# A change to a kernel

A Trainium2 kernel in raw Bass. Each change is traced through the code before it is run; then its result is given, and at the end why.

## The inputs

The reference program's inputs, by name, type and shape:

~~~text
x: float32 [625, 1024]
src: int32 [10625]
dst: int32 [10625]
edge_type_8: int32 [10625]
edge_weight: float32 [10625]
L0_gnn_W: float32 [1024, 1024]
L0_mix_Wq: float32 [1024, 1024]
L0_mix_Wk: float32 [1024, 1024]
L0_mix_Wv: float32 [1024, 1024]
L0_mix_proj: float32 [1024, 256]
L0_ffn_router_w: float32 [1024, 16]
L0_ffn_router_b: float32 [16]
L0_ffn_w_gate: float32 [16, 1024, 1408]
L0_ffn_w_up: float32 [16, 1024, 1408]
L0_ffn_w_down: float32 [16, 1408, 1024]
L0_ffn_sw_gate: float32 [1024, 1408]
L0_ffn_sw_up: float32 [1024, 1408]
L0_ffn_sw_down: float32 [1408, 1024]
L1_gnn_weight: float32 [8, 1024, 1024]
L1_gnn_root: float32 [1024, 1024]
L1_gnn_bias: float32 [1024]
L1_gnn_w_gate: float32 [2048, 1024]
L1_gnn_b_gate: float32 [1024]
L1_mix_Wqkv: float32 [1024, 3072]
L1_mix_bqkv: float32 [3072]
L1_mix_Wout: float32 [1024, 1024]
L1_mix_bout: float32 [1024]
L1_mix_omega: float32 [64, 256]
L1_ffn_w_router: float32 [1024, 8]
L1_ffn_w1: float32 [8, 1024, 64]
L1_ffn_w3: float32 [8, 1024, 64]
L1_ffn_w2: float32 [8, 64, 1024]
L1_ffn_ws1: float32 [1024, 64]
L1_ffn_ws3: float32 [1024, 64]
L1_ffn_ws2: float32 [64, 1024]
~~~

## The kernel

This version passes the check below. Parts that the changes do not touch are left out, as marked.

~~~python
import concourse.bass as bass
from concourse import mybir
ALU = mybir.AluOpType
ACT = mybir.ActivationFunctionType
F32 = mybir.dt.float32
F32R = mybir.dt.float32r
BF16 = mybir.dt.bfloat16
I32 = mybir.dt.int32
U32 = mybir.dt.uint32
U16 = mybir.dt.uint16
I16 = mybir.dt.int16
AX = mybir.AxisListType.X
N, D, T, TP = 625, 1024, 5, 125
NT, H = 628, 314
KD = D // 128
EC = 85
# ... lines 17 to 22 stand in the diff
FB = F0 // 128
NF1 = 5
EPS = 1e-5
SLAB = 212800
# ... lines 27 to 32 stand in the diff
    def __init__(self, nc, name, step=1):
        self.name, self.sem, self.step, self.n, self.at = name, nc.alloc_semaphore(name), step, 0, {}
    def up(self, *keys):
        self.n += self.step
        for k in keys:
            self.at[k] = self.n
        return self.sem, self.step
class Quiet:
# ... lines 41 to 45 left out
    def snap(self, *a, **k):
        return 0
# ... lines 48 to 50 left out
    def wait_ge(self, sig, *key):
        v = sig.n if not key else sig.at.get(key[0], 0) if self.counting else sig.at[key[0]]
        if v > self.had.get(sig.name, 0):
            self.e.wait_ge(sig.sem, v)
            self.had[sig.name] = v
class Banks:
    def __init__(self, nc):
        self.ps = nc.alloc_psum_tensor("ps", [128, 8, 512], F32)
# ... lines 59 to 61 left out
        self.next, self.held, self.group, self.need, self.outs = 0, set(), {}, {}, {}
        self.last = [None] * 8
    def count(self):
        n = [0] * 8
        for key, got in self.group.items():
# ... lines 67 to 71 left out
    def take(self, key, n=1, wide=1):
        got, at = [], self.next
# ... lines 74 to 82 left out
        self.next = at
# ... lines 84 to 87 left out
        self.group[key] = got
        return got
    def before(self, key, i=None):
        return self.need[key][i] if i is not None else [x for y in self.need[key] for x in y]
    def out(self, key, i=0, tag=None):
        self.outs.setdefault((key, i), []).append(tag)
        return self.emptied[self.group[key][i]].sem, 1
    def done(self, key, i=0, tag=None):
        return self.emptied[self.group[key][i]], (key, i, tag)
    def empty(self, key, i=0):
        return self.emptied[self.group[key][i]], ("all", key, i)
    def one(self, b, rows=128, a=0, n=512):
        return self.ps[0:rows, b, a:a + n]
    def two(self, b, rows=slice(0, 128)):
        return self.ps[rows, b:b + 2, 0:H]
# ... lines 103 to 107 left out
    def __init__(self, key, src, n, region, keep=None, pool=False, raw=None):
        self.key, self.src, self.n, self.region, self.keep, self.pool, self.raw = key, src, n, region, keep, pool, raw
class Weights:
    def __init__(self, m):
        self.m, self.all, self.of = m, [], {}
    def add(self, key, src, n, region, **how):
        self.of[key] = len(self.all)
        self.all.append(Chunk(key, src, n, region, **how))
    def place(self, raws, rings):
        for r in range(4):
            mine = [c for c in self.all if c.region == r]
            was, held, slot, i = {}, {}, 0, 0
# ... lines 120 to 133 left out
    def due(self, key, done, ahead=None):
        i = self.of[key]
        r = self.all[i].region
        end = min(i + (ahead or len(self.rings[r])), len(self.all))
# ... lines 138 to 142 left out
        self.nc, self.base, self.size = nc, (nc.sbuf_base + 31) // 32 * 32, size
        nc.alloc_sbuf_tensor("slab", [128, size // 4], F32)
    def at(self, name, off, n, dt=F32):
        assert off % 32 == 0 and off + n * (2 if dt in (BF16, U16, I16) else 4) <= self.size, (name, off, n)
        return self.nc.alloc_sbuf_tensor_at(name, [128, n], dt, offset=self.base + off)[:, :]
def mm(e, out, l, r, start, stop):
    return e.matmul(out, l, r, start=start, stop=stop, skip_group_check=True)
# ... lines 150 to 155 left out
def tt(e, out, x, y, op):
    return e.tensor_tensor(out, x, y, op)
def ts(e, out, x, s1, s2, op0, op1=None):
    return e.tensor_scalar(out, x, s1, s2, op0) if op1 is None else e.tensor_scalar(out, x, s1, s2, op0, op1)
def stt(e, out, x, s, y, op0, op1):
    return e.scalar_tensor_tensor(out=out, in0=x, scalar=s, in1=y, op0=op0, op1=op1)
def lo_of(e, lo, src, hi):
    return e.tensor_tensor(lo, src, hi.bitcast(F32), ALU.subtract)
def rows(ap, k):
    return ap.rearrange("p (t d) -> p t d", t=k)
def two(ap):
    return ap.rearrange("p (i n) -> p i n", i=2)
def W2(a, lo, hi, half):
    return a[lo * 128:hi * 128, half * 512:(half + 1) * 512].rearrange("(k p) c -> p k c", p=128)
class Program:
    def __init__(self, nc, a, out):
        self.nc, self.a, self.out = nc, a, out
# ... lines 173 to 179 stand in the diff
        self.ei = nc.dram_tensor("scr_ei", (E0 * C0 + 2 * N, D), F32).ap()
        self.eo = nc.dram_tensor("scr_eo", (E0 * C0, D), F32).ap()
        self.ps = Banks(nc)
# ... lines 183 to 185 left out
        for f0, n in self.width.items():
            for f in range(f0, f0 + n):
# ... lines 188 to 197 stand in the diff
        self.oR1 = o; o += 2 * 5120 * 4
        self.oR2 = o; o += 2 * 5024 * 4 + 64
# ... lines 200 to 205 left out
        def at(name, off, n, dt=F32):
            m[name] = M.at(name, off, n, dt)
        def pair(name, off, n):
            at(name + "_h", off, n, F32R)
            at(name + "_l", off + (n * 4 + 31) // 32 * 32, n, F32R)
        R1, R2, R3, U, W = self.oR1, self.oR2, self.oR3, self.oU, self.oW
# ... lines 212 to 229 left out
        pair("proj", U, 2048)
        pair("xk", R3, 2048)
        pair("g", R3, 2048)
        pair("gq", U, 2048)
        pair("kv0", R3, 2048)
        pair("kf", R3 + 16384, 1280)
# ... lines 236 to 253 stand in the diff
        at("y", R1, T * D)
        for i, n in enumerate(("s1", "s2")):
            pair(n, R1 + 20480 + i * 8000, 4 * S2)
            at(n, R1 + 20480 + i * 8000 + 4000, 4 * S2)
        pair("s5", R1 + 36480, 4 * TP)
# ... lines 259 to 262 left out
        places = {("B11", 0): W + 16384, ("B11", 1): W + 20480, ("T1", 0): W + 24576, ("T1", 1): W, ("T2", 0): W + 4096, ("T2", 1): W + 8192,
# ... lines 264 to 333 left out
        at("self", U + 7680, NF1 * 128)
        o = [self.oS]
        def small(name, n, dt=F32):
            at(name, o[0], n, dt)
            o[0] += (n * (2 if dt == BF16 else 4) + 31) // 32 * 32
# ... lines 339 to 345 stand in the diff
        small("ones", 128, F32R)
        small("trib", 128, BF16)
        small("oneb", 128, BF16)
# ... lines 349 to 353 left out
        B = o[0]
        small("et1", 1280)
# ... lines 356 to 366 stand in the diff
        S1 = o[0]
        for n in ("srcf", "dstf", "typf", "w", "bk", "blk"):
            small(n, EC)
        small("dat", EC * 4)
        small("gblk", NG)
# ... lines 372 to 404 left out
    def s(self, name):
        if name not in self.sigs:
            self.sigs[name] = Sig(self.nc, name)
        return self.sigs[name]
    def landed(self, name):
        name = "landed_" + RAWS.get(name, name)
        if name not in self.sigs:
            self.sigs[name] = Sig(self.nc, name, 16)
        return self.sigs[name]
    def weights(self):
        a, m = self.a, self.m
        W = self.W = Weights(m)
# ... lines 417 to 516 left out
        for sig in self.sigs.values():
# ... lines 518 to 576 left out
    def sync(self, e):
        q = Line(e, self.counting)
        a, m = self.a, self.m
        for i, n in enumerate(("src", "dst", "edge_type_8")):
            e.dma_start(m["ei"][0:TP, i * EC:(i + 1) * EC], a[n].rearrange("(p c) -> p c", p=TP)).then_inc(*self.landed(n).up(0))
        e.dma_start(m["cst"][:, 128:176], a["cst"][:, 128:176]).then_inc(*self.landed("cst").up(0))
        e.dma_start(m["w"][0:TP, :], a["edge_weight"].rearrange("(p c) -> p c", p=TP)).then_inc(*self.landed("edge_weight").up(0))
        e.dma_start(m["bcol"], a["bcol"]).then_inc(*self.landed("bcol").up(0))
# ... lines 585 to 591 stand in the diff
                    e.dma_start(rows(self.x, T)[i:j, t, :], a["x"][t * TP + i:t * TP + j, :]).then_inc(*self.landed(f"x{t}").up(0))
# ... lines 593 to 609 left out
            dst = c.at.rearrange("p (k c) -> p k c", k=c.src.shape[1]) if len(c.src.shape) == 3 else c.at
# ... lines 611 to 624 left out
    def a_high(self, q, key, ahead=None):
# ... lines 626 to 633 left out
        elif c.key in (("rw1", 0), ("zgate", 1, 0, 3)):
# ... lines 635 to 645 left out
    def v_low(self, q, key, ahead=None):
# ... lines 647 to 664 left out
    def t_pair(self, q, key):
        b, = self.ps.take(key, 1, 2)
        for emptied in self.ps.before(key):
            q.wait_ge(*emptied)
        return self.ps.halves(b)
    def t_trn(self, q, key, name="T"):
        outs = self.t_pair(q, key)
        hi, lo = self.t_chunk(q, key)
# ... lines 673 to 677 left out
        group = (name, *more, h)
# ... lines 679 to 689 left out
        group = (name, *more, h)
# ... lines 691 to 717 left out
        self.ps.held = set()
# ... lines 719 to 723 left out
    def v_add_x(self, q, group, h, stats=None):
# ... lines 725 to 735 left out
    def v_stats(self, q, L, t, c):
        o = self.m["st"][0:TP, t * 12 + c * 6:t * 12 + c * 6 + 6]
# ... lines 738 to 740 left out
    def v_aggregate(self, q, t):
# ... lines 742 to 748 stand in the diff
                q.wait_ge(self.landed("cst_all"), 0)
# ... lines 750 to 753 left out
        self.ps.held = set()
    def t_feature(self, q, n, o):
        e, m, ps = q.e, self.m, self.ps
# ... lines 757 to 762 left out
        hi, lo = self.t_chunk(q, (n, o))
# ... lines 764 to 768 left out
    def t_count(self, q, name, nb, scan):
        e, m, ps = q.e, self.m, self.ps
        tot = scan[0:TP, EC - 1:nb * EC:EC]
        b, = ps.take(("counts", name), 1)
        for emptied in ps.before(("counts", name)):
            q.wait_ge(*emptied)
        q.wait_ge(self.s("sorted"), (name, "scan"))
        q.wait_ge(self.s("sorted"), "trib")
        mm(e, ps.one(b, TP, 0, nb), m["trib"][0:TP, 0:TP], tot, True, True)
        mm(e, ps.one(b, TP, 64, nb), m["oneb"][0:TP, 0:TP], tot, True, True).then_inc(*self.s("sort_sums").up(name))
# ... lines 779 to 812 left out
    def v_features(self, q):
        e, m, S = q.e, self.m, self.s("sorted")
        srcf, dstf, typf, w_, bk, blk = (m[n][0:TP, :] for n in ("srcf", "dstf", "typf", "w", "bk", "blk"))
# ... lines 816 to 818 left out
        e.memset(m["zrow"], 0.0).then_inc(*self.s("row_of_zeros").up(0))
        q.wait_ge(self.landed("src"), 0)
        e.tensor_copy(srcf, m["ei"][0:TP, 0:EC]).then_inc(*S.up("srcf"))
        q.wait_ge(self.landed("dst"), 0)
        e.tensor_copy(dstf, m["ei"][0:TP, EC:2 * EC]).then_inc(*S.up("dstf"))
        q.wait_ge(self.landed("edge_type_8"), 0)
        e.tensor_copy(typf, m["ei"][0:TP, 2 * EC:]).then_inc(*S.up("typf"))
        q.wait_ge(S, "srcf")
        ts(e, blk, srcf, float(TP), None, ALU.is_ge).then_inc(*S.up())
# ... lines 828 to 852 stand in the diff
            for c in range(2):
                self.v_stats(q, 0, t, c)
            self.v_aggregate(q, t)
            if 0 < t < T - 1:
# ... lines 857 to 863 stand in the diff
           bucket.unsqueeze(1).to_broadcast([TP, nb, EC]), ALU.is_equal).then_inc(*self.s("sorted").up())
    def v_rank(self, q, name, a, b, soh, ssc):
        c = slice(a * EC, b * EC)
        q.wait_ge(self.s("sorted"))
        q.e.tensor_tensor_scan(self.m[ssc][0:TP, c], self.m["oneb"][0:TP, 0:1].to_broadcast([TP, (b - a) * EC]), self.m[soh][0:TP, c],
                               0.0, ALU.mult, ALU.add).then_inc(*self.s("sorted").up((name, "scan")))
    def v_ends(self, q, name, nb, size, scan):
        e, m, ps, S = q.e, self.m, self.ps, self.s("sorted")
        nch, end, base, n32, one, had = (m[n][0:TP, i:i + nb] for n, i in (("lg", 0), ("lg", nb), ("pr", 0), ("n32", 0), ("o1", 0), ("o2", 0)))
        group = ("counts", name)
        b = ps.group[group][0]
        before, total = ps.one(b, TP, 0, nb), ps.one(b, TP, 64, nb)
        own = m[scan][0:TP, EC - 1:nb * EC:EC]
        e.memset(one, 1.0).then_inc(*S.up())
        q.wait_ge(self.s("sort_sums"), name)
        e.tensor_copy(end, total).then_inc(*S.up())
        tt(e, had, before, own, ALU.add).then_inc(*S.up())
        q.wait_ge(S)
        e.tensor_copy(nch, end).then_inc(*S.up())
        e.tensor_copy(base, before).then_inc(*ps.out(group))
        q.wait_ge(S)
        q.wait_ge(*ps.done(group))
        tt(e, nch[:, 1:], end[:, 1:], end[:, 0:nb - 1], ALU.subtract).then_inc(*S.up())
        tt(e, base[:, 1:], base[:, 1:], had[:, 0:nb - 1], ALU.subtract).then_inc(*S.up())
        q.wait_ge(S)
        ts(e, nch, nch, 1.0, 1.0 / size, ALU.max, ALU.mult).then_inc(*S.up())
        q.wait_ge(S)
        ts(e, n32, nch, 0.5 - 0.5 / size, None, ALU.add).then_inc(*S.up())
        q.wait_ge(S)
        e.tensor_copy(nch, n32).then_inc(*S.up())
        q.wait_ge(S)
        e.tensor_tensor_scan(end, one, nch, 0.0, ALU.mult, ALU.add).then_inc(*S.up())
        q.wait_ge(S)
        tt(e, nch, end, nch, ALU.subtract).then_inc(*S.up())
        q.wait_ge(S)
        ts(e, nch, nch, float(size), -1.0, ALU.mult, ALU.add).then_inc(*S.up())
        q.wait_ge(S)
        tt(e, base, base, nch, ALU.add).then_inc(*S.up())
# ... lines 902 to 912 stand in the diff
        ts(e, off, at[0:1, :], float(unit), None, ALU.mult).then_inc(*S.up(key))
    def v_placed(self, q, name, a, b, base):
        e, m, S = q.e, self.m, self.s("sorted")
        soh, ssc, st = {"weighted": ("wsoh", "wssc", "wst"), "related": ("soh", "ssc", "st1")}[name]
        of = lambda n: m[n][0:TP, a * EC:b * EC].rearrange("p (b c) -> p b c", b=b - a)
        st = m[st][0:TP, 0:(b - a) * EC].rearrange("p (b c) -> p b c", b=b - a)
        q.wait_ge(S)
        tt(e, st, of(ssc), base[:, a:b].unsqueeze(2).to_broadcast([TP, b - a, EC]), ALU.add).then_inc(*S.up())
        q.wait_ge(S)
# ... lines 922 to 927 stand in the diff
        e, S = q.e, self.s("sorted")
        idx = idx[0:TP, :]
        q.wait_ge(S)
        ts(e, idx, pos, 1.0 / 128, 1.0 / 256 - 0.5, ALU.mult, ALU.add).then_inc(*S.up())
        q.wait_ge(S)
        e.tensor_copy(tmp, idx).then_inc(*S.up())
        q.wait_ge(S)
        stt(e, pos, tmp, -128.0, pos, ALU.mult, ALU.add).then_inc(*S.up())
        q.wait_ge(S)
        stt(e, pos, pos, float(nch), tmp, ALU.mult, ALU.add).then_inc(*S.up())
        q.wait_ge(S)
        e.tensor_copy(idx, pos).then_inc(*S.up(key))
    def v_sort(self, q, step):
        e, m, S = q.e, self.m, self.s("sorted")
        srcf, dstf, typf, bk, blk = (m[n][0:TP, :] for n in ("srcf", "dstf", "typf", "bk", "blk"))
        dat = m["dat2"][0:TP, :].rearrange("p (c f) -> p c f", f=4)
# ... lines 944 to 964 left out
        if step == 6:
            self.v_index(q, bk, blk, NW, m["idx"], "idx")
        if step == 7:
            self.v_groups(q, self.ends[0], m["gblk"][0:TP, :], m["goff"][0:1, :], D, "goff")
    def p_sort(self, q):
# ... lines 970 to 976 stand in the diff
        q.wait_ge(self.s("sorted"), "dat")
# ... lines 978 to 984 stand in the diff
        q.wait_ge(self.landed("no_edges"), 1)
        e.dma_start(m["se"], wedges).then_inc(*self.landed("sorted_edges").up(0))
    def p_scatter(self, q, part):
        q.wait_ge(self.s("sorted"), "goff")
        for c in range(part * 10, min(part * 10 + 10, EC)):
            to = bass.IndirectOffsetOnAxis(ap=self.m["idx"][0:TP, c:c + 1].bitcast(U32), axis=0)
            q.e.indirect_dma_start(self.d_edges, to, self.m["dat2"][0:TP, 4 * c:4 * c + 4], None).then_inc(*self.landed("edges").up(c))
# ... lines 992 to 1004 left out
    def t_turn_norm(self, q, L, t):
        e, ps = q.e, self.ps
        buf, _ = self.layernorm_of(L)
        key = ("ln", L, t)
# ... lines 1009 to 1054 left out
        ps = self.ps
# ... lines 1056 to 1062 left out
        S = self.s("deviation")
# ... lines 1064 to 1067 left out
        S = self.s("deviation")
# ... lines 1069 to 1086 left out
        key = ("ln", L, t)
# ... lines 1088 to 1128 left out
        m, ps = self.m, self.ps
# ... lines 1130 to 1140 left out
    def t_mix0(self, q):
        e, m, ps = q.e, self.m, self.ps
        S = self.s("mix0_sums")
# ... lines 1144 to 1159 left out
        for k in range(KD):
# ... lines 1161 to 1167 left out
            ins.then_inc(*S.up(("xk", k)))
        q.wait_ge(*ps.done("Wq", 3, "low"))
        for c in range(2):
            outs = self.t_pair(q, ("qf", c))
            for k in range(KD):
                w = slice(k * 256 + c * 128, k * 256 + (c + 1) * 128)
# ... lines 1174 to 1180 stand in the diff
        for k in range(KD):
            hi, lo = self.t_chunk(q, ("WvT", k))
            q.wait_ge(*ps.done(("xk", k), 0, "low"))
            for c in range(2):
                w = slice(k * 256 + c * 128, k * 256 + (c + 1) * 128)
# ... lines 1186 to 1191 stand in the diff
        q.wait_ge(self.s("sorted"), "ones")
        q.wait_ge(self.s("elu_low"), ("qf", 1, 1))
# ... lines 1194 to 1199 left out
    def t_num(self, q, h, t):
        m, ps = self.m, self.ps
        key = ("num", h, t)
        b, = ps.take(key, 1)
        for emptied in ps.before(key):
            q.wait_ge(*emptied)
        q.wait_ge(*ps.done("kv", 3, "low"))
        for c in range(2):
            w = slice(c * 1024 + h * 512, c * 1024 + (h + 1) * 512)
            ins = mm3(q.e, [ps.one(b, TP)], self.Tt(c, t, "qf"), [(m["kv0_h"][:, w], m["kv0_l"][:, w])], c == 0, c == 1)
        ins.then_inc(*self.s("mix0_sums").up(key))
# ... lines 1211 to 1213 left out
    def a_elu_exp(self, q, piece):
        group, h, _, x0, x1, hi, _ = piece
# ... lines 1216 to 1220 left out
    def a_elu_high(self, q, piece):
        group, h, _, x0, x1, hi, _ = piece
        q.wait_ge(*self.ps.done(group, 0, h))
        q.e.activation(hi, x1, ACT.Copy).then_inc(*self.s("elu_high").up((*group, h)))
    def a_mix0(self, q):
        e, m, ps = q.e, self.m, self.ps
# ... lines 1227 to 1234 left out
        for k in range(KD):
            q.wait_ge(self.s("mix0_sums"), ("xk", k))
            e.activation(m["xk_h"][:, k * 256:(k + 1) * 256], ps.one(ps.group["xk", k][0], 128, 0, 256), ACT.Copy).then_inc(*ps.out(("xk", k), 0, "high"))
        for piece in pieces[T:]:
            self.a_elu(q, piece)
        for h in range(2):
            for i in range(4):
                self.a_high(q, ("W0", h, i))
            for t in range(T):
                q.wait_ge(self.s("product"), ("W0", h, "t", t))
# ... lines 1245 to 1250 stand in the diff
        q.wait_ge(self.s("row_of_zeros"), 0)
        e.dma_start(self.ei[0:E0 * C0, :].rearrange("(p r) (c d) -> p (r c) d", p=112, d=128),
                    m["zrow"][0:112, :].unsqueeze(1).to_broadcast([112, 112, 128])).then_inc(*self.landed("no_tokens").up(0))
# ... lines 1254 to 1264 left out
        group, h, src, x0, x1, hi, lo = piece
        key = (*group, h)
# ... lines 1267 to 1275 left out
        e, ps = q.e, self.ps
        group, h, src, x0, x1, hi, lo = piece
        key = (*group, h)
# ... lines 1279 to 1283 left out
    def v_mix0(self, q):
        e, m, ps = q.e, self.m, self.ps
# ... lines 1286 to 1301 left out
        for h in range(2):
            for i in range(4):
                self.v_low(q, ("W0", h, i))
                self.v_sort(q, 4 * h + i)
            for t in range(T):
                hi, lo = self.spread(h, t)
                q.wait_ge(*ps.done(("W0", h), t, "high"))
# ... lines 1309 to 1335 stand in the diff
        q.wait_ge(self.s("mix0_sums"), key)
# ... lines 1337 to 1408 stand in the diff
            if t == T - 1:
                for s in range(3):
                    self.t_turn_norm(q, 1, s)
            bs = ps.take(("agg", t), 2)
            for emptied in ps.before(("agg", t)):
                q.wait_ge(*emptied)
            q.wait_ge(self.s("A_low"), t)
            for h in range(2):
                for s in range(T):
                    c = slice(s * NT + t * TP, s * NT + (t + 1) * TP)
                    ins = mm3(e, [ps.one(bs[h], TP)], (m["aw_h"][0:TP, c], m["aw_l"][0:TP, c]), [self.spread(h, s)], s == 0, s == T - 1)
                ins.then_inc(*self.s("aggregated").up(("half", t, h), *((t,) if h else ())))
# ... lines 1421 to 1434 stand in the diff
            for h in range(2):
                c = slice(t * D + h * 512, t * D + (h + 1) * 512)
                q.wait_ge(self.s("aggregated"), ("half", t, h))
# ... lines 1438 to 1447 left out
    def t_route(self, q, R, step):
        e, m, ps = q.e, self.m, self.ps
        if step == 0:
            key = (("rw", "rw1")[R], 0)
            outs = self.t_pair(q, key)
            both, _ = self.t_chunk(q, key)
# ... lines 1454 to 1501 left out
        e, m, ps, S = q.e, self.m, self.ps, self.s("routed")
# ... lines 1503 to 1514 left out
        both = m["lg2"][0:TP, :].rearrange("p (t e) -> p t e", t=T)
# ... lines 1516 to 1558 left out
        e, m, S = q.e, self.m, self.s("routed")
# ... lines 1560 to 1571 left out
        e, m, ps, S = q.e, self.m, self.ps, self.s("routed")
# ... lines 1573 to 1626 left out
        e, m, ps = q.e, self.m, self.ps
# ... lines 1628 to 1644 left out
        e, m, ps = q.e, self.m, self.ps
# ... lines 1646 to 1695 left out
        ps, xin = self.ps, self.m["xin"]
# ... lines 1697 to 1704 left out
        ps = self.ps
# ... lines 1706 to 1717 left out
        ps = self.ps
# ... lines 1719 to 1727 left out
        ps = self.ps
# ... lines 1729 to 1740 left out
        e, m, ps = q.e, self.m, self.ps
# ... lines 1742 to 1789 left out
        hi, _, src = self.entered(x, j)
# ... lines 1791 to 1797 left out
        hi, lo, src = self.entered(x, j)
# ... lines 1799 to 1805 left out
        hi, _, src = self.turned(x, j)
# ... lines 1807 to 1811 left out
        hi, lo, src = self.turned(x, j)
# ... lines 1813 to 1825 left out
        e, m, ps = q.e, self.m, self.ps
# ... lines 1827 to 1868 left out
        end = len(self.units)
# ... lines 1870 to 1880 left out
        m, ps = self.m, self.ps
# ... lines 1882 to 1934 left out
        m, ps = self.m, self.ps
# ... lines 1936 to 1939 left out
        key = ("sum", g)
# ... lines 1941 to 1956 left out
        off, to = m[f"go{c % 2}"], m[f"gs{c % NS}"]
# ... lines 1958 to 1964 left out
        q.e.activation(to, off, ACT.Relu, bias=m["sd"][:, 0:1], scale=-1.0).then_inc(*self.s("row_targets").up(c))
# ... lines 1966 to 1976 left out
        m, ps = self.m, self.ps
# ... lines 1978 to 2019 left out
        ps = self.ps
# ... lines 2021 to 2029 left out
        src = W2(self.a["rel"][r], 2 * i, 2 * i + 2, int(n[2]) - 1)
        q.e.dma_start(self.m[f"{n}_{j}"].rearrange("p (k c) -> p k c", k=2), src).then_inc(*self.landed(f"{n}_{j}").up(r))
    def s_blocks(self, q):
        for j, key in ((0, ("rel", 0, 1, 2)), (1, ("rel", 0, 1, 3))):
# ... lines 2034 to 2054 left out
        e, m, ps = q.e, self.m, self.ps
# ... lines 2056 to 2087 left out
        m, ps = self.m, self.ps
# ... lines 2089 to 2095 left out
        m, ps = self.m, self.ps
        key = ("k", p, s)
# ... lines 2098 to 2106 left out
        m, ps = self.m, self.ps
        key = ("q", p, s)
# ... lines 2109 to 2117 left out
        m, ps = self.m, self.ps
        key = ("kv", p, s)
# ... lines 2120 to 2131 left out
        ps = self.ps
        key = ("kw", p, s)
# ... lines 2134 to 2141 left out
        m, ps = self.m, self.ps
        key = ("out", p, s)
        outs = self.t_pair(q, key)
# ... lines 2145 to 2152 left out
        ps = self.ps
# ... lines 2154 to 2159 left out
        dst, et = ("kp" if kind == "k" else "qp") + str(s), m["et0" if kind == "k" else "et1"]
        return dst, (lambda z, c: z[0:rows_, c]), et
    def a_feature(self, q, kind, p, s):
        e, m, ps = q.e, self.m, self.ps
        dst, cut, et = self.feature_of(kind, p, s)
# ... lines 2165 to 2168 left out
        for i, (c, src) in enumerate(self.pieces(kind, p, s)):
# ... lines 2170 to 2173 left out
        m, ps = self.m, self.ps
        dst, cut, et = self.feature_of(kind, p, s)
# ... lines 2176 to 2181 left out
        e, m, ps = q.e, self.m, self.ps
# ... lines 2183 to 2185 left out
        A, B = slice(0, 64), slice(64, 128)
# ... lines 2187 to 2200 left out
        e, m, ps = q.e, self.m, self.ps
# ... lines 2202 to 2211 left out
        e, m, ps = q.e, self.m, self.ps
# ... lines 2213 to 2255 left out
        hi, lo = (self.m["va_" + j][0:TP, :].rearrange("p (t z c) -> p t z c", t=T, z=4)[:, ta:tb, 0:4:3, :] for j in "hl")
# ... lines 2257 to 2289 left out
        m, ps = self.m, self.ps
# ... lines 2291 to 2299 left out
        e, m, ps = q.e, self.m, self.ps
# ... lines 2301 to 2341 left out
        self.ps.next = 6
# ... lines 2343 to 2363 left out
        ps = self.ps
# ... lines 2365 to 2396 left out
        m, ps = self.m, self.ps
# ... lines 2398 to 2437 left out
        hi, src, _ = self.block(r, s)
# ... lines 2439 to 2449 left out
        hi, src, lo = self.block(r, s)
# ... lines 2451 to 2458 left out
        elif n in ("T1", "T2") and (n, j) != ("T1", 0):
# ... lines 2460 to 2476 left out
        ps = self.ps
# ... lines 2478 to 2481 left out
        g, tag, places = copies[s]
# ... lines 2483 to 2488 left out
        ps = self.ps
# ... lines 2490 to 2492 left out
        g, tag, had, step, places = sums[s]
# ... lines 2494 to 2562 left out
        S = self.s("edge_columns")
# ... lines 2564 to 2576 left out
        ps = self.ps
# ... lines 2578 to 2581 left out
        e, m, ps = q.e, self.m, self.ps
        S = self.s("counts")
# ... lines 2584 to 2618 left out
        S = self.s("mixed")
# ... lines 2620 to 2625 left out
        S = self.s("mixed")
# ... lines 2627 to 2629 left out
        S, z = self.s("mixed"), self.m["s5"].rearrange("p (k n) -> p k n", k=4)
# ... lines 2631 to 2648 left out
        for b, key, slot in self.blocks():
# ... lines 2650 to 2930 left out
    def v_weighted(self, q):
# ... lines 2932 to 2934 left out
        o1, o2 = (m[n][0:TP, 0:T * ne].rearrange("p (t e) -> p t e", t=T) for n in ("o1", "o2"))
# ... lines 2936 to 2941 left out
        stt(e, cwa[:, :, 0:8], pr, 2.0 / 3.0, o1, ALU.mult, ALU.mult).then_inc(*S.up((1, "cwa")))
def _arrays(i):
    import numpy as np
    f = {k: np.asarray(v) for k, v in i.items()}
    def cb(W):
        k, n = W.shape[0] // 128, W.shape[1] // 128
        return W.reshape(k, 128, n, 128).transpose(2, 1, 0, 3).reshape(n, 128, k * 128)
    def padc(W, n):
# ... lines 2950 to 2958 stand in the diff
        sel[c // 64, c] = 1.0
    sel[8, 576:640] = 1.0
    half = np.full((64, 256), -0.5, np.float32)
    om = f["L1_mix_omega"]
    om2 = np.concatenate([np.concatenate([om, half], axis=0), np.concatenate([half, om], axis=0)], axis=1)
# ... lines 2964 to 3001 left out
~~~

## The check

Each version is built for the chip and then run in the instruction-level simulator with its race detector on. The run must end, and the outputs must be finite and agree with the reference within bounds. A version can fail by a data race, a semaphore race, a deadlock, NaN or inf, wrong values, a read of memory that it has not written, or a refusal by the build. The simulator fills memory that was never written with NaN and refuses most reads of bytes that still belong to an earlier tile.

## Change 1, to the kernel above

~~~diff
--- before.py
+++ after.py
@@ -17,6 +17,7 @@
 NG, GC = 32, 3
 NW = NG * GC
 NCB = NW // 2
+NA, NB, NQ = 108, T * T, 36
 NR, NH, NS = 6, 3, 6
 SUM0, SUM1 = 14, 178
 E0, C0, F0 = 16, 98, 1408
@@ -27,6 +28,8 @@
 UPS = ((0, 512), (512, 1024), (1024, F0))
 STEPS = [(n, j) for n in ("B11", "T1", "T2") for j in range(2)] + [("B21", 0), ("T3", 0), ("T3", 1), ("B21", 1), ("B22", 0), ("B22", 1), ("T4", 0), ("T4", 1)]
 NSTEP = len(STEPS)
+NREG = 27
+FIRST = ((0, 0), (0, 0), (0, 5), (5, 10), (10, 15), (15, 20), (20, 26), (26, 32))
 S2 = 2 * TP
 RAWS = {f"wk{i}": f"raw{i}" for i in range(6)} | {n: f"raw{i}" for i, n in enumerate(("B12_0", "B12_1", "B22_0", "B22_1", "B21_0", "B21_1"))} | {"B11_0": "wr0", "B11_1": "wr1"}
 class Sig:
@@ -173,7 +176,7 @@
         self.memory(nc)
         m = self.m
         self.d_xn = nc.dram_tensor("scr_xn", (TP, T * D), F32).ap()
-        self.d_wedges = nc.dram_tensor("scr_wedges", (128 * NW, 4), F32).ap()
+        self.d_wedges = nc.dram_tensor("scr_wedges", (128 * NA, 4), F32).ap()
         self.d_edges = nc.dram_tensor("scr_edges", (128 * NW, 4), F32).ap()
         self.d_y = nc.dram_tensor("scr_y", (8 * N, D), F32).ap()
         self.d_inv = nc.dram_tensor("scr_inv", (N, 8), F32).ap()
@@ -188,10 +191,11 @@
                 self.units += [("gate", f0, f), ("up", f0, f)]
             self.units += [("down", f0, h) for h in range(2)]
         self.x = m["x"][0:TP, :]
-        self.ident, self.iota = m["cst"][:, 0:128], m["cst"][:, 128:128 + NT]
+        self.ident, self.iota = m["cst"][:, 0:128], m["cst"][:, 128:256]
         self.weights()
         self.summed_at = {SUM0 + c * (SUM1 - SUM0) // NW: c for c in range(NW)}
         self.regs = [nc.alloc_register(mybir.EngineType.DVE, f"adj{i}") for i in range(8)]
+        self.places = [nc.alloc_register(mybir.EngineType.PE, f"place{i}") for i in range(NREG)]
     def memory(self, nc):
         M = Memory(nc, SLAB)
         o = 0
@@ -236,18 +240,17 @@
         pair("qf", R3 + 26624, 1256)
         at("hx0", R3 + 36672, 320)
         at("hx1", R3 + 37952, 320)
-        at("Aw", R2, T * NT)
         pair("aw", R2 + 12576, 3140)
-        for i in range(14):
-            at(f"od{i}", U + i * 2528 if i < 5 else R2 + 12576 + (i - 5) * 2528, NT, F32R)
-        for i in range(12):
-            at(f"lc{i}", U + 16736 + i * 512 if i < 7 else R2 + 37696 + (i - 7) * 512, 128, BF16)
-        for i in range(4):
-            for j, n in enumerate(("lh", "ll")):
-                at(f"{n}{i}", U + 12640 + (2 * i + j) * 512, 128, F32R)
-        at("wsoh", R2, T * EC, BF16)
-        at("wssc", R2 + 864, T * EC, BF16)
-        at("wst", R2 + 2592, T * EC)
+        for i in range(NQ):
+            at(f"od{i}", R2 + i * 512, 128, F32R)
+            o = U + i * 1024 if i < 20 else R2 + 18432 + (i - 20) * 1024
+            at(f"lh{i}", o, 128, F32R)
+            at(f"ll{i}", o + 512, 128, F32R)
+        for i in range(24):
+            at(f"lc{i}", R3 + 16384 + i * 256, 128, BF16)
+        at("wsoh", R2, NB * EC, BF16)
+        at("wssc", R2 + 4256, NB * EC, BF16)
+        at("wst", R2 + 8512, NB * EC)
         at("soh", U, T * EC, BF16)
         at("ssc", U + 864, T * EC, BF16)
         at("st1", U + 2592, T * EC)
@@ -339,7 +342,8 @@
         def spair(name, n):
             small(name + "_h", n, F32R)
             small(name + "_l", n, F32R)
-        small("cst", 128 + NT)
+        small("cst", 256)
+        small("off", NA, I32)
         at("tri", R2 + 27232, 128)
         S0 = o[0]
         small("zrow", 128)
@@ -356,11 +360,10 @@
         at("row", B, 1024)
         at("bh1", B, 1024, F32R)
         at("rwp", B, 1024, F32R)
-        at("none", B, NW * 4)
-        at("se", B, NW * 4)
-        pair("sw", B + 1984, NW)
-        at("off", B + 2752, NG, I32)
-        at("n32", B + 2880, T, I32)
+        at("none", B, NA * 4)
+        at("se", B, NA * 4)
+        pair("sw", B + 1984, NA)
+        at("n32", B + 2880, NB, I32)
         at("widx", B + 3040, EC, I32)
         at("idx", B + 3392, EC, I32)
         at("dat2", B + 3744, EC * 4)
@@ -585,7 +588,7 @@
         e.dma_start(m["tri"], a["tri"]).then_inc(*self.landed("tri").up(0))
         for c in self.W.all:
             if c.key == ("Wk", 6):
-                for i, j in ((0, 128), (176, 128 + NT)):
+                for i, j in ((0, 128), (176, 256)):
                     e.dma_start(m["cst"][:, i:j], a["cst"][:, i:j]).then_inc(*self.landed("cst_all").up(0))
             for t in {("Wk", 2): (0, 1, 2), ("Wk", 3): (3,), ("Wk", 4): (4,)}.get(c.key, ()):
                 for i, j in shares(TP):
@@ -742,7 +745,7 @@
         q.wait_ge(self.s("stats"), self.stats_at)
         q.e.bn_aggr(self.m["mv"][0:TP, 2 * t:2 * t + 2], self.m["st"][0:TP, t * 12:(t + 1) * 12]).then_inc(*self.s("deviation").up())
     def t_features(self, q):
-        self.t_count(q, "weighted", T, self.m["wssc"])
+        self.t_count(q, "weighted", NB, self.m["wssc"])
         self.ps.held = set(self.ps.take("Wk", 4))
         for o in range(KD):
             for t in {6: (0,), 7: (1,)}.get(o, ()):
@@ -828,25 +831,32 @@
         for j in range(2, T):
             q.wait_ge(S)
             stt(e, blk, srcf, float(TP * j), blk, ALU.is_ge, ALU.add).then_inc(*S.up("blk"))
+        q.wait_ge(S, "dstf")
+        ts(e, bk, dstf, float(TP), None, ALU.is_ge).then_inc(*S.up())
+        for j in range(2, T):
+            q.wait_ge(S)
+            stt(e, bk, dstf, float(TP * j), bk, ALU.is_ge, ALU.add).then_inc(*S.up())
         dat = m["dat"][0:TP, :].rearrange("p (c f) -> p c f", f=4)
         q.wait_ge(S)
         stt(e, dat[:, :, 0], blk, -float(TP), srcf, ALU.mult, ALU.add)
-        e.tensor_copy(dat[:, :, 1], dstf)
+        stt(e, dat[:, :, 1], bk, -float(TP), dstf, ALU.mult, ALU.add).then_inc(*S.up())
+        q.wait_ge(S)
+        stt(e, bk, bk, float(T), blk, ALU.mult, ALU.add).then_inc(*S.up())
         q.wait_ge(self.landed("edge_weight"), 0)
         e.tensor_copy(dat[:, :, 2], w_)
         e.tensor_copy(dat[:, :, 3], typf).then_inc(*S.up("dat"))
         q.wait_ge(self.landed("cst"), 0)
-        self.v_buckets(q, T, blk, "wsoh")
-        self.v_rank(q, "weighted", 0, T, "wsoh", "wssc")
+        self.v_buckets(q, NB, bk, "wsoh")
+        self.v_rank(q, "weighted", 0, NB, "wsoh", "wssc")
         q.wait_ge(self.landed("tri"), 0)
         e.tensor_copy(m["trib"], m["tri"]).then_inc(*S.up("trib"))
         self.v_low(q, ("proj", 0))
         self.v_low(q, ("proj", 1))
         self.v_low(q, ("Wk", 0))
-        end, base = self.v_ends(q, "weighted", T, 128 * GC, "wssc")
-        self.v_placed(q, "weighted", 0, T, base)
-        self.v_positions(q, "weighted", T, bk)
-        self.v_index(q, bk, w_, NW, m["widx"], "widx")
+        end, base = self.v_ends(q, "weighted", NB, 128, "wssc")
+        self.v_placed(q, "weighted", 0, NB, base)
+        self.v_positions(q, "weighted", NB, bk)
+        self.v_index(q, bk, w_, NA, m["widx"], "widx")
         self.v_low(q, ("Wk", 1))
         for t in range(T):
             q.wait_ge(self.landed(f"x{t}"), 0)
@@ -857,7 +867,7 @@
                 self.v_low(q, ("Wk", t + 1))
         self.xd = self.s("stats"), self.stats_at
         self.v_layernorm0(q)
-        self.v_groups(q, end, m["o2"][0:1, 0:NG], m["off"][0:1, :], NT, "off")
+        self.v_groups(q, end, m["lg2"][0:1, 0:NA], m["off"][0:1, :], 128, "off")
     def v_buckets(self, q, nb, bucket, soh):
         q.wait_ge(self.s("sorted"))
         tt(q.e, self.m[soh][0:TP, :].rearrange("p (b c) -> p b c", b=nb), self.iota[0:TP, 0:nb].unsqueeze(2).to_broadcast([TP, nb, EC]),
@@ -902,11 +912,11 @@
         return end, base
     def v_groups(self, q, end, at, off, unit, key):
         e, S = q.e, self.s("sorted")
-        iota = self.iota[0:at.shape[0], 0:NG]
+        iota = self.iota[0:at.shape[0], 0:at.shape[1]]
         end = end[0:at.shape[0], :]
         q.wait_ge(S)
         ts(e, at, iota, end[:, 0:1], None, ALU.is_ge).then_inc(*S.up())
-        for b in range(1, T - 1):
+        for b in range(1, end.shape[1] - 1):
             q.wait_ge(S)
             stt(e, at, iota, end[:, b:b + 1], at, ALU.is_ge, ALU.add).then_inc(*S.up())
         q.wait_ge(S)
@@ -922,6 +932,13 @@
         tt(e, st, st, of(soh), ALU.mult).then_inc(*S.up())
     def v_positions(self, q, name, nb, pos):
         st = self.m[{"weighted": "wst", "related": "st1"}[name]][0:TP, 0:nb * EC]
+        S = self.s("sorted")
+        while nb > T:
+            n = nb // 2
+            q.wait_ge(S)
+            tt(q.e, st[:, 0:n * EC], st[:, 0:n * EC], st[:, (nb - n) * EC:nb * EC], ALU.add).then_inc(*S.up())
+            nb -= n
+        st = st[:, 0:nb * EC]
         q.wait_ge(self.s("sorted"))
         q.e.tensor_reduce(pos, st.rearrange("p (b c) -> p c b", b=nb), AX, ALU.add).then_inc(*self.s("sorted").up())
     def v_index(self, q, pos, tmp, nch, idx, key):
@@ -970,7 +987,7 @@
         e, m = q.e, self.m
         q.wait_ge(self.s("sorted"), "none")
         wedges = self.d_wedges.rearrange("(p c) f -> p (c f)", p=128)
-        e.dma_start(wedges, m["none"][:, 0:NW * 4]).then_inc(*self.landed("no_edges").up(0))
+        e.dma_start(wedges, m["none"]).then_inc(*self.landed("no_edges").up(0))
         self.p_low(q, ("proj", 1))
         self.p_low(q, ("Wk", 1))
         q.wait_ge(self.s("sorted"), "widx")
@@ -978,7 +995,7 @@
         q.wait_ge(self.landed("no_edges"), 0)
         for c in range(EC):
             if c == 30:
-                e.dma_start(self.d_edges.rearrange("(p c) f -> p (c f)", p=128), m["none"]).then_inc(*self.landed("no_edges").up(1))
+                e.dma_start(self.d_edges.rearrange("(p c) f -> p (c f)", p=128), m["none"][:, 0:NW * 4]).then_inc(*self.landed("no_edges").up(1))
             to = bass.IndirectOffsetOnAxis(ap=m["widx"][0:TP, c:c + 1].bitcast(U32), axis=0)
             e.indirect_dma_start(self.d_wedges, to, m["dat"][0:TP, 4 * c:4 * c + 4], None).then_inc(*self.landed("weighted_edges").up(c))
         q.wait_ge(self.landed("weighted_edges"), EC - 1)
@@ -1174,7 +1191,9 @@
                 ins = mm3(e, outs, (m["gq_h"][:, w], m["gq_l"][:, w]), self.Tk(k), k == 0, k == KD - 1)
             ins.then_inc(*S.up(("qf", c)))
         self.t_nat(q, "W0", 0, KD, self.Tt, last=lambda: self.t_count(q, "related", T, m["ssc"]))
+        ps.next = 7
         self.t_nat(q, "W0", 1, KD, self.Tt)
+        ps.next = 4
         bs = ps.take("kv", 4)
         for emptied in ps.before("kv"):
             q.wait_ge(*emptied)
@@ -1186,6 +1205,7 @@
                 R = [(hi[:, i * 512:(i + 1) * 512], lo[:, i * 512:(i + 1) * 512]) for i in range(2)]
                 ins = mm3(e, [ps.one(bs[2 * c]), ps.one(bs[2 * c + 1])], (m["xk_h"][:, w], m["xk_l"][:, w]), R, k == 0, k == KD - 1)
             ins.then_inc(*self.s("product").up(("WvT", k)))
+        ps.next = 0
         b, = ps.take("zs", 1)
         for emptied in ps.before("zs"):
             q.wait_ge(*emptied)
@@ -1245,6 +1265,7 @@
                 e.activation(self.spread(h, t)[0], ps.one(ps.group["W0", h][t], TP), ACT.Copy).then_inc(*ps.out(("W0", h), t, "high"))
         for k in range(KD):
             self.a_high(q, ("WvT", k))
+            self.a_adjacency(q, *FIRST[k])
         for i in range(4):
             q.wait_ge(self.s("product"), ("WvT", KD - 1))
             e.activation(m["kv0_h"][:, i * 512:(i + 1) * 512], ps.one(ps.group["kv"][i]), ACT.Copy).then_inc(*ps.out("kv", i, "high"))
@@ -1309,27 +1330,19 @@
                 lo_of(e, lo, ps.one(ps.group["W0", h][t], TP), hi).then_inc(*ps.out(("W0", h), t, "low"))
         for k in range(KD):
             self.v_low(q, ("WvT", k))
-            if k < T:
-                q.wait_ge(self.s("product"), ("W0", 1, 3))
-                e.memset(m["Aw"][0:TP, k * NT:(k + 1) * NT], 0.0).then_inc(*self.s("zeros").up("Aw"))
-        se = m["se"].rearrange("p (c f) -> p c f", f=4)
-        q.wait_ge(self.landed("sorted_edges"), 0)
-        e.tensor_copy(m["sw_h"], se[:, :, 2]).then_inc(*self.s("edge_weights").up("high"))
-        q.wait_ge(self.s("edge_weights"), "high")
-        lo_of(e, m["sw_l"], se[:, :, 2], m["sw_h"]).then_inc(*self.s("edge_weights").up("low"))
-        for c in range(7):
-            self.v_targets(q, c)
-        for i in range(4):
-            c = slice(i * 512, (i + 1) * 512)
-            q.wait_ge(*ps.done("kv", i, "high"))
-            lo_of(e, m["kv0_l"][:, c], ps.one(ps.group["kv"][i]), m["kv0_h"][:, c]).then_inc(*ps.out("kv", i, "low"))
+            if k == 1:
+                self.v_edge_weights(q)
+            for c in range(*FIRST[k]):
+                self.v_targets(q, c)
         nrm = m["nrm"][0:TP, :]
         q.wait_ge(self.s("mix0_sums"), "zs")
         ts(e, nrm, ps.one(ps.group["zs"][0], TP, 0, 500)[:, 0:500:100], 1e-8, None, ALU.add).then_inc(*ps.out("zs"))
         q.wait_ge(*ps.done("zs"))
         e.reciprocal(nrm, nrm).then_inc(*self.s("over_sum").up(0))
-        for c in range(7, 14):
-            self.v_targets(q, c)
+        for i in range(4):
+            c = slice(i * 512, (i + 1) * 512)
+            q.wait_ge(*ps.done("kv", i, "high"))
+            lo_of(e, m["kv0_l"][:, c], ps.one(ps.group["kv"][i]), m["kv0_h"][:, c]).then_inc(*ps.out("kv", i, "low"))
     def v_num(self, q, h, t):
         c = slice(t * D + h * 512, t * D + (h + 1) * 512)
         key = ("num", h, t)
@@ -1337,72 +1350,100 @@
         q.wait_ge(self.s("over_sum"), 0)
         stt(q.e, self.x[:, c], self.ps.one(self.ps.group[key][0], TP), self.m["nrm"][0:TP, t:t + 1], self.x[:, c], ALU.mult, ALU.add).then_inc(*self.ps.out(key))
         self.xd = self.ps.done(key)
+    def by_itself(self, c):
+        return c % 3 == 2
+    def t_zero(self, q, b):
+        for sig, key in self.zeroed_over[b]:
+            q.wait_ge(sig, key)
+        q.wait_ge(self.s("row_of_zeros"), 0)
+        for i in range(2):
+            mm(q.e, self.ps.one(b, TP, i * 256, 256), self.m["oneb"][0:1, 0:TP], self.m["zrow"][0:1, :].bitcast(BF16), True, True)
     def t_adjacency(self, q):
         e, m, ps = q.e, self.m, self.ps
-        for g in range(NG):
-            outs = self.t_pair(q, ("weight", g))
-            for c in range(g * GC, (g + 1) * GC):
-                od = m[f"od{c % 14}"]
-                q.wait_ge(self.s("targets"), c)
-                for j, n in enumerate(("lh", "ll")):
+        last = (0, 1, 2, 3, 3, 4, 4)
+        self.zeroed_over = [[x for x in (ps.last[b],) if x] for b in range(7)]
+        for b in range(7):
+            ps.last[b] = (self.s("A_low"), last[b])
+        ps.held = set(range(7))
+        A = ps.ps[0:TP].rearrange("p b n -> p (b n)")
+        for c in range(NA):
+            if c % NREG == 0:
+                q.wait_ge(self.s("sorted"), "off")
+                e.reg_load(self.places, m["off"][0:1, c:c + NREG])
+            if c % 4 == 0 and c < 28:
+                self.t_zero(q, c // 4)
+            q.wait_ge(self.s("targets"), c)
+            to = A[:, bass.ds(e.snap(self.places[c % NREG], min_val=0, max_val=(NB - 1) * 128), TP + 1)]
+            for j, n in enumerate(("lh", "ll")):
+                if not self.by_itself(c):
                     q.wait_ge(self.s("sources_weighted"), (("high", "low")[j], c))
-                    for h in range(2):
-                        ins = mm(e, outs[h][0:TP], m[f"{n}{c % 4}"][:, 0:TP], od[:, h * H:(h + 1) * H], c == g * GC and j == 0, c == g * GC + GC - 1 and j == 1)
-                ins.then_inc(*self.s("chunk").up(c))
-            if g % 2 == 0 and g < 4 * T - 4:
-                self.t_num(q, g // 2 // T, g // 2 % T)
-        for t in range(3, T):
-            self.t_num(q, 1, t)
-    def a_adjacency(self, q):
-        e, m, ps = q.e, self.m, self.ps
-        for c in range(NW):
-            lc, lh, ll = m[f"lc{c % 12}"], m[f"lh{c % 4}"], m[f"ll{c % 4}"]
+                ins = mm(e, to, m[f"{n}{c % NQ}"][:, 0:TP], m[f"od{c % NQ}"][:, 0:TP + 1], False, j == 1)
+            ins.then_inc(*self.s("chunk").up(c))
+            if c % 12 == 11 and c // 12 < 8:
+                self.t_num(q, c // 12 // T, c // 12 % T)
+        self.t_num(q, 1, 3)
+        ps.held, ps.next = set(), 0
+        self.t_num(q, 1, 4)
+    def a_adjacency(self, q, a=32, b=NA):
+        e, m = q.e, self.m
+        for c in range(a, b):
+            if self.by_itself(c):
+                continue
+            lc, lh, ll = m[f"lc{self.unweighted(c) % 24}"], m[f"lh{c % NQ}"], m[f"ll{c % NQ}"]
             q.wait_ge(self.s("sources"), c)
             q.wait_ge(self.s("edge_weights"), "low")
-            if c < 4:
-                q.wait_ge(self.s("sorted"), "goff")
-            else:
-                q.wait_ge(self.s("chunk"), c - 4)
+            q.wait_ge(self.s("product"), ("W0", 1, 3))
+            if c >= NQ:
+                q.wait_ge(self.s("chunk"), c - NQ)
             e.activation(lh, lc, ACT.Copy, scale=m["sw_h"][:, c:c + 1].bitcast(F32)).then_inc(*self.s("sources_weighted").up(("high", c)))
             e.activation(ll, lc, ACT.Copy, scale=m["sw_l"][:, c:c + 1].bitcast(F32)).then_inc(*self.s("sources_weighted").up(("low", c)))
+    def unweighted(self, c):
+        return c // 3 * 2 + c % 3
+    def v_edge_weights(self, q):
+        e, m = q.e, self.m
+        se = m["se"].rearrange("p (c f) -> p c f", f=4)
+        q.wait_ge(self.landed("sorted_edges"), 0)
+        e.tensor_copy(m["sw_h"], se[:, :, 2]).then_inc(*self.s("edge_weights").up("high"))
+        q.wait_ge(self.s("edge_weights"), "high")
+        lo_of(e, m["sw_l"], se[:, :, 2], m["sw_h"]).then_inc(*self.s("edge_weights").up("low"))
     def v_targets(self, q, c):
-        if c < 14:
-            q.wait_ge(self.s("sorted"), "idx")
+        m = self.m
+        if c < NQ:
             q.wait_ge(self.s("product"), ("W0", 1, 3))
         else:
-            q.wait_ge(self.s("chunk"), c - 14)
-        ts(q.e, self.m[f"od{c % 14}"], self.iota, self.m["se"][:, 4 * c + 1:4 * c + 2], None, ALU.is_equal).then_inc(*self.s("targets").up(c))
+            q.wait_ge(self.s("chunk"), c - NQ)
+        src, dst = (m["se"][:, 4 * c + i:4 * c + i + 1] for i in range(2))
+        if self.by_itself(c):
+            q.wait_ge(self.s("edge_weights"), "low")
+            for n, w in (("lh", "sw_h"), ("ll", "sw_l")):
+                ts(q.e, m[f"{n}{c % NQ}"], self.iota, src, m[w][:, c:c + 1].bitcast(F32), ALU.is_equal, ALU.mult)
+        ts(q.e, m[f"od{c % NQ}"], self.iota, dst, None, ALU.is_equal).then_inc(*self.s("targets").up(c))
     def v_adjacency(self, q):
-        e, m, ps, regs = q.e, self.m, self.ps, self.regs
-        for g in range(NG):
-            if g % 2 and g < 4 * T - 4:
-                self.v_num(q, g // 2 // T, g // 2 % T)
-            for c in range(g * GC + 14, min(g * GC + 17, NW)):
+        for g in range(NA // 12):
+            for c in range(32 + 12 * g, min(44 + 12 * g, NA)):
+                if g and c == 32 + 12 * g + 6 and g < 9:
+                    self.v_num(q, (g - 1) // T, (g - 1) % T)
                 self.v_targets(q, c)
-            if g % 8 == 0:
-                q.wait_ge(self.s("sorted"), "off")
-                e.reg_load(regs, m["off"][0:1, g:g + 8])
-            q.wait_ge(self.s("chunk"), g * GC + GC - 1)
-            if g:
-                q.wait_ge(*ps.done(("weight", g - 1)))
-            else:
-                q.wait_ge(self.s("zeros"), "Aw")
-            v = e.snap(regs[g % 8], min_val=0, max_val=(T - 1) * NT)
-            o = two(m["Aw"][0:TP, bass.ds(v, NT)])
-            tt(e, o, ps.two(ps.group["weight", g][0], slice(0, TP)), o, ALU.add).then_inc(*ps.out(("weight", g)))
+            if 44 + 12 * g > NA and g and 32 + 12 * g + 6 >= NA:
+                self.v_num(q, (g - 1) // T, (g - 1) % T)
     def p_adjacency(self, q):
         e, m = q.e, self.m
         se = m["se"].rearrange("p (c f) -> p c f", f=4)
         q.wait_ge(self.landed("sorted_edges"), 0)
-        q.wait_ge(self.s("sorted"), "idx")
-        for c in range(NW):
-            if c > 11:
-                q.wait_ge(self.s("sources_weighted"), ("low", c - 12))
-            elif c > 6:
-                q.wait_ge(self.s("product"), ("W0", 1, 3))
-            e.tensor_scalar(m[f"lc{c % 12}"], self.iota[:, 0:128], se[:, c, 0:1], None, ALU.is_equal).then_inc(*self.s("sources").up(c))
+        q.wait_ge(self.s("mix0_sums"), ("xk", KD - 1))
+        for c in range(NA):
+            if self.by_itself(c):
+                continue
+            u = self.unweighted(c)
+            if u > 23:
+                b = next(x for x in range(NA) if not self.by_itself(x) and self.unweighted(x) == u - 24)
+                q.wait_ge(self.s("sources_weighted"), ("low", b))
+            e.tensor_scalar(m[f"lc{u % 24}"], self.iota, se[:, c, 0:1], None, ALU.is_equal).then_inc(*self.s("sources").up(c))
     def by_targets(self, n, t):
         return self.m[n][0:TP, :].rearrange("p (s n) -> p s n", s=T)[:, :, t * TP:(t + 1) * TP]
+    def summed_weights(self, t):
+        A = self.ps.ps[0:TP].rearrange("p b n -> p (b n)")
+        return A[:, t * T * 128:(t + 1) * T * 128].rearrange("p (s n) -> p s n", s=T)[:, :, 0:TP]
     def t_spread(self, q):
         e, m, ps = q.e, self.m, self.ps
         for t in range(T):
@@ -1421,14 +1462,14 @@
     def a_spread(self, q):
         e, m = q.e, self.m
         for t in range(T):
-            q.wait_ge(*self.ps.done(("weight", NG - 1)))
-            e.activation(self.by_targets("aw_h", t), self.by_targets("Aw", t), ACT.Copy).then_inc(*self.s("A_high").up(t))
+            q.wait_ge(self.s("chunk"), NA - 1)
+            e.activation(self.by_targets("aw_h", t), self.summed_weights(t), ACT.Copy).then_inc(*self.s("A_high").up(t))
         self.a_high(q, ("om", 0))
     def v_spread(self, q):
         e, m, ps = q.e, self.m, self.ps
         for t in range(T):
             q.wait_ge(self.s("A_high"), t)
-            lo_of(e, self.by_targets("aw_l", t), self.by_targets("Aw", t), self.by_targets("aw_h", t)).then_inc(*self.s("A_low").up(t))
+            lo_of(e, self.by_targets("aw_l", t), self.summed_weights(t), self.by_targets("aw_h", t)).then_inc(*self.s("A_low").up(t))
             if t in (1, 2):
                 self.v_num(q, 1, t + 2)
         for t in range(T):
@@ -2950,9 +2991,9 @@
         return np.concatenate([W, np.zeros((W.shape[0], n - W.shape[1]), W.dtype)], axis=1)
     def twice(W):
         return cb(padc(np.concatenate([padc(W, 16), W], axis=1), 128))[0]
-    cst = np.zeros((128, 128 + NT), np.float32)
+    cst = np.zeros((128, 256), np.float32)
     cst[:, 0:128] = np.eye(128)
-    cst[:, 128:128 + NT] = np.arange(NT)[None, :]
+    cst[:, 128:256] = np.arange(128)[None, :]
     tri = np.triu(np.ones((128, 128), np.float32), 1)
     sel = np.zeros((128, NF1 * 128), np.float32)
     for c in range(8 * 64):
~~~

### Trace

1. Hunks in order.
- `NA, NB, NQ = 108, 25, 36`; `NREG = 27`; `FIRST` ranges.
- `d_wedges` grows to 128*NA rows; `iota` shrinks to 128 columns; 27 PE registers `places`.
- Layout: `Aw` removed; `od` at R2, `lh`/`ll` in U and R2+18432, `lc` at R3+16384; `wsoh`, `wssc`, `wst` grow to NB*EC; `off` becomes a `small` of NA; `none`, `se`, `sw` grow to NA; `n32` to NB.
- `cst` DMA to 256; `t_count` with NB.
- `v_features`: `bk` = 5*dst block + src block; sort over 25 buckets, size 128; `v_groups` into `lg2`; halving tree in `v_positions`.
- `p_sort`: `none` slices swapped.
- `t_mix0`: `ps.next` = 7, 4, 0.
- `a_mix0`/`v_mix0`: early adjacency work, `kv0_l` moved after `zs`.
- `t_zero`, `t_adjacency`: accumulation straight into PSUM banks 0..6 at a register offset.
- `a_adjacency`, `v_targets`, `v_adjacency`, `p_adjacency`: new rings and waits.
- `a_spread`/`v_spread` read `summed_weights` from PSUM.

2. Chunk count. 125*85 = 10625 edges, 83.01 chunks of 128. With 25 buckets the sum of ceilings is at most floor(83.01+25) = 108 = NA. Largest offset 24*128 = 3072, plus 126 columns = 3198 < 7*512. Each offset is a multiple of 128, so no write crosses a bank. `reg_load` at c = 0, 27, 54, 81 reads `off[c:c+27]`, ending at 108.

3. Layout around B. `se` is 432*4 = 1728 bytes < 1984. `sw_h` B+1984..2416; `sw_l` starts at 1984+448 = 2432, ends 2864 < 2880. `n32` 2880..2980 < 3040. `wsoh` 4250 bytes < 4256; `wssc` ends 8506 < 8512; `wst` ends 17012, under `tri` at 27232. `od` ends at R2+18432, where `lh20` starts; `ll35` ends at 34816 < 40256. The small area loses 2016 bytes (`cst`) and gains 448. The sizes of `lg`, `pr`, `o1`, `o2`, `lg2` (50, 25, 25, 25, 108 needed) are left out.

4. Can the bf16 scan lose counts over 25 buckets? The running count per partition is at most 85, exact in bf16; `t_count` sums in fp32 PSUM, columns 0..24 and 64..88, disjoint. The `cst` DMA gives iota 0..47, enough for 25 buckets. `v_groups` needs iota 0..107 from `cst_all`; what orders vector behind it is left out. Tree: nb 25→13 (adds blocks 13..24 into 0..11), 13→7, 7→4; every block is kept, ranges disjoint, each add behind `q.wait_ge(S)`.

5. `bk` reuse. `stt(e, dat[:, :, 1], bk, ...).then_inc(*S.up())` then `q.wait_ge(S)` closes the overwrite of `bk`. `v_buckets` waits on `sorted` before reading it.

6. Are the zeroing matmuls sound? `zrow[0:1, :]` is 128 fp32 = 256 bf16, K = 1, output 125 x 256. Both use `start=True`. The Trainium skill, PSUM — Partial Sum Buffer, states that a first matmul clears the bits over the whole bank, and a later matmul without it overwrites where a bit is clear. So columns 0..255 hold zero with clear bits after the second one: the first chunk overwrites and sets, later ones add. The sum is the same. All 512 columns are written, so nothing unwritten is read.

7. Is a bank zeroed before its first chunk? Bank k is zeroed at c = 4k. Bucket 4k lives first in bank k; `ALU.max` with 1.0 gives each bucket at least one chunk, so its first chunk is c ≥ 4k. Matmuls complete in program order per TensorE: Matmul & The Clock Gate in the Trainium skill. No zeroing follows a chunk in its bank. Padding chunks go to bucket 24, with values from `none`.

8. Banks before zeroing. `zeroed_over` takes `ps.last[b]`; with `kv` at 4..7 and `zs` at 0, `t_zero` waits on their emptying. The format of `last` and the waits built from it are left out. Vector empties `zs` then `kv` without needing any chunk, since `FIRST` covers c < 32 < NQ. `t_num` can use only bank 7 while 0..6 are held.

9. Rings on `od`/`lh`/`ll`. For c ≥ 36 both writers wait `chunk, c - NQ`. For c < 36 both wait `product ("W0", 1, 3)`; the old wait on `idx`/`goff` is dropped on ScalarE, yet `a_adjacency` waits `sources` and `edge_weights low`, the latter raised at k = 1, after `v_sort` step 7 on vector, whose `v_groups` waits `sorted` throughout. That covers `soh`, `ssc`, `st1` in U. `proj` and `gq` in U are PE reads before W0. For `by_itself(c)`, `lh`/`ll` carry no increment; `targets c` rides on the next vector instruction of the same strict FIFO queue.

10. `lc` at R3+16384 overlays `kf` (`kf_h` to +21504, `kf_l` beyond; `lc` ends at 22528). `p_adjacency` waits `mix0_sums ("xk", 7)`, the last PE use of `kf` as far as printed. `lc` reuse: c = 36 has u = 24, b = 0, waits `sources_weighted ("low", 0)`. `kv0` at R3..R3+16384 stays clear.

11. Deadlock with `v_num`. PE issues `t_num` #j after c = 12j+11, needing `v_num` #j-1. Vector runs #g-1 before c = 38+12g; PE needs targets only to 12g+11 by then. g = 6: range 104..107, 110 ≥ 108 and 116 > 108, so #5 runs by the tail clause; g = 7, 8 run #6, #7. g = 5: 104 > 108 is false, #4 ran at c = 98. `t_num` #6 after c = 83 needs #5, which follows vector's c = 107, which waits chunk 71: done. #7 after c = 95 needs #6, available. `t_num(1,3)` needs #7. `t_num(1,4)` takes bank 0 behind `A_low 0`; `v_spread` raises it at t = 0, runs (1,3) at t = 1 and (1,4) at t = 2. No cycle.

12. PSUM readers in the spread. Column ranges: t0 0..639 (banks 0,1), t1 640..1279 (1,2), t2 1280..1919 (2,3), t3 1920..2559 (3,4), t4 2560..3199 (5,6). `last = (0, 1, 2, 3, 3, 4, 4)` matches. `a_spread` waits only `q.wait_ge(self.s("chunk"), NA - 1)` for every t, so the copy for t = 1 follows t = 0 directly. `v_spread` t = 0 waits `A_high 0` and reads banks 0,1 on partitions 0..124. Is ScalarE's t = 1 read of bank 1 ordered against VectorE's t = 0 read of bank 1? No line orders them. The Trainium skill, PSUM — Partial Sum Buffer, states that two engines on one bank and quadrant collide, read against read and disjoint columns included. Banks 2 (t1/t2) and 3 (t2/t3) repeat it. In the old code these reads were of SBUF `Aw`.

13. `aw_h` at R2+12576 overlays `od24`..`ll35`; the write waits chunk 107, and `aw_l` follows through `A_high`. Closed.

14. Weighing. Counts, zeroing, rings and the `v_num` order close. The unordered ScalarE and VectorE reads of shared banks 1, 2, 3 in the spread stand on printed lines and overlap on the natural schedule. Unseen sizes in step 3 could refuse the build earlier, but nothing printed shows it. The forecast is a PSUM bank conflict, reported as a data race.

Verdict before the run: it fails with a data race (chance of passing: 42 in 100).

### Result

The version failed with a data race.

~~~text
PsumBankConflict: PSUM bank conflict (core 0): DVE READ(ps) and the earlier Activation READ(ps) both use PSUM bank 1, partitions 0-31, and nothing orders them: the earlier instruction is Activation instruction #252 and engine DVE is only synchronized with Activation instructions through #251.
Prior Instruction I-16428 : ACT Activation out=[dt.float32r@aw_h_108_set+125:[[3140, 125], [628, 5], [1, 125]]] in=[dt.float32@ps_set+640:[[4096, 125], [128, 5], [1, 125]], 0, 1, 0] func=ActivationFunctionType.Copy  update:S[A_high]++1
Current Instruction I-20736 : DVE TensorTensor wait:S[A_high]>=1 out=[dt.float32r@aw_l_109_set:[[3140, 125], [628, 5], [1, 125]]] in=[dt.float32@ps_set:[[4096, 125], [128, 5], [1, 125]], dt.float32@aw_h_108_set:[[3140, 125], [628, 5], [1, 125]]] op=AluOpType.subtract  update:S[A_low]++1
~~~

## Trying a fix

Step 12 found this fault. The DVE read at `ps` offset 0 (t = 0) is unordered with Activation #252, at offset 640 (t = 1), on bank 1. `a_spread` must wait for the previous `A_low`, which also covers banks 2 and 3.

~~~diff
--- before.py
+++ after.py
@@ -1464,4 +1464,6 @@
         for t in range(T):
             q.wait_ge(self.s("chunk"), NA - 1)
+            if t:
+                q.wait_ge(self.s("A_low"), t - 1)
             e.activation(self.by_targets("aw_h", t), self.summed_weights(t), ACT.Copy).then_inc(*self.s("A_high").up(t))
         self.a_high(q, ("om", 0))
~~~

Each ScalarE copy now follows the previous VectorE subtraction, and each subtraction already follows its own copy, so the two engines alternate over banks 0 to 6. The new waits close no cycle: `v_num(q, 1, 4)`, which precedes `A_low` 3, needs only `t_num(1, 4)`, which waits for `A_low` 0. Left-out users of the freed banks or the overlaid bytes could still hide a second fault, but the printed bank releases match the column ranges. Chance of passing: 82 in 100.

The patched version passed the check.

The run confirms that one wait in `a_spread` clears the conflict through the end of the check; the patched version was not run on a chip. It cures the fault and gives up the two engines' overlap in the spread. At t = 4 it adds more order than needed: t = 3 reads banks 3 and 4, t = 4 reads 5 and 6. "needs only `t_num(1, 4)`" is false: `v_num` also waits for `over_sum`. No cycle follows.

## Why change 1 failed

The deciding rule comes from the Trainium skill, PSUM — Partial Sum Buffer: two engines on one bank and quadrant collide, reads against reads and disjoint columns included. In the passing kernel these lines read `Aw`, an SBUF tensor, so no bank was shared. By that page a chip would raise a collision error and give wrong reads when the accesses overlap (not run).

The trace in hindsight. Step 12 decided it; the repeats on banks 2 and 3 were never reported by a run. Step 11's bound of 12g+11 is where PE issues `t_num` #g, which waits for `v_num` #g-1; `v_num` #g-1 itself needs `t_num` #g-1, issued after c = 12g-1. Step 9 misplaces the dropped `idx` wait: ScalarE had waited on `goff`, and the `idx` waits were in `v_targets` and `p_adjacency`. Step 13 gives `aw_h` the span of the pair: `aw_h` ends at R2+25136, inside `ll26`, and `aw_l` covers the rest up to `ll35`; both writes follow chunk 107, so its finding stands. The result settles step 3's doubt: the build accepted the unseen sizes. Steps 3, 4 (vector's order behind `cst_all`), 8 (what `last` holds for the banks of `kv` and `zs`) and 10 (last use of `kf`) rested on left-out lines. Step 8 calls the format of `last` and the waits built from it left out, but the change prints a pair of signal and key for `ps.last[b]`, and `t_zero` prints its waits; only the lines that fill `last` and use it in `take` are left out. The patched version adds only the `A_low` wait in `a_spread`, so the rings, the zeroing, the values in `last` and the `v_num` order pass in the simulator as the change wrote them.

To carry over. When a change moves a buffer from SBUF into PSUM and two engines read it piece by piece, map each piece to its 512-column banks and check that a wait orders every ScalarE and VectorE pair that shares a bank and quadrant, even reads of disjoint columns.
